# A change to a kernel

A Trainium2 kernel in raw Bass. Each change is traced through the code before it is run; then its result is given, and at the end why.

## The inputs

From the reference program:

~~~python
kernel_name = 'mk_conv_seq_d1_conv_nchw256_r4_8aa79f'
~~~

The reference program's inputs, by name, type and shape:

~~~text
x: float32 [16, 64, 16, 16]
L0_conv_norm1_g: float32 [64]
L0_conv_norm1_b: float32 [64]
L0_conv_in_w: float32 [192, 64]
L0_conv_in_b: float32 [192]
L0_conv_out_w: float32 [64, 64]
L0_conv_out_b: float32 [64]
L0_conv_proj_w: float32 [64, 64]
L0_conv_proj_b: float32 [64]
L0_conv_norm2_g: float32 [64]
L0_conv_norm2_b: float32 [64]
L0_conv_fc1_w: float32 [256, 64]
L0_conv_fc1_b: float32 [256]
L0_conv_fc2_w: float32 [64, 256]
L0_conv_fc2_b: float32 [64]
~~~

## The kernel

This version passes the check below.

~~~python
from contextlib import ExitStack
import numpy as np
import concourse.bass as bass
from concourse import mybir
F32 = mybir.dt.float32
F32R = mybir.dt.float32r
ALU = mybir.AluOpType
ACT = mybir.ActivationFunctionType
AX = mybir.AxisListType
B, C, HH, WW = 16, 64, 16, 16
WIN, SHIFT = 8, 4
HEADS = 8
D = C // HEADS
HIDDEN = 4 * C
EPS = 1e-6
P = 128
TOK = HH * WW
TILES = B // 2
L = WIN * WIN
BLK = TOK // P
GRP = BLK * 2
SLOTS = 4
RG = SLOTS * D
M2 = HIDDEN // P
STEP = 2 * TOK
STEPS = TILES // 2
ALL = TILES * TOK
QB = 4
VB = 5
AHEAD = 3
NV = 10
B1, BQK, QS, BV, OUTB, PROJB, B2, FC2B, FC1B = 0, 1, 2, 3, 4, 5, 6, 7, 8
E_VEC = 0
E_SEL = E_VEC + NV
E_SPREAD = E_SEL + 8
E_ONES = E_SPREAD + 16
E_SLOT = E_ONES + 2
E_ROW = E_SLOT + SLOTS
E_G1 = E_ROW + 2
E_IN = E_G1 + 2
EARLY = E_IN + 3 * C
LATE = HIDDEN + M2 * C + 2 * P + C
def swin_block_kernel(nc, x_tok_d, x_ch_d, early_d, ident_d, late_d, out_d):
    ctx = ExitStack()
    with ctx:
        def sb(name, shape, dtype=F32):
            return ctx.enter_context(nc.sbuf_tensor(name, shape, dtype))
        def bank(name, n=1):
            return ctx.enter_context(nc.psum_tensor(name, [P, n, 512], F32))
        def sem(name):
            return ctx.enter_context(nc.semaphore(name))
        x_tok = sb("x_tok", [P, ALL])
        x_ch = sb("x_ch", [P, ALL])
        early = sb("early", [P, EARLY])
        ident_sb = sb("ident_sb", [P, P])
        ident = ident_sb[:]
        late = sb("late", [P, LATE])
        vec = early[:, E_VEC:E_VEC + NV]
        sel8 = early[:, E_SEL:E_SEL + 8]
        spread16 = early[:, E_SPREAD:E_SPREAD + 16]
        ones2 = early[:, E_ONES:E_ONES + 2]
        slot_mask = early[:, E_SLOT:E_SLOT + SLOTS]
        row_mask = early[:, E_ROW:E_ROW + 2]
        g1 = early[:, E_G1:E_G1 + 1]
        g2 = early[:, E_G1 + 1:E_G1 + 2]
        w_in_t = early[:, E_IN:EARLY]
        w_fc1_t = late[:, 0:HIDDEN]
        w_fc2_t = late[:, HIDDEN:HIDDEN + M2 * C]
        w_v_x = late[0:C, HIDDEN + M2 * C:HIDDEN + M2 * C + P]
        out_w_x = late[0:C, HIDDEN + M2 * C + P:HIDDEN + M2 * C + 2 * P]
        proj_w_t = late[0:C, HIDDEN + M2 * C + 2 * P:LATE]
        mean_w = sb("mean_w", [C, P])
        w_scaled = sb("w_scaled", [P, 3 * C])
        w_qkv = sb("w_qkv", [P, 3 * C])
        b_qk = sb("b_qk", [P, 1])
        b_v = sb("b_v", [P, 1])
        w_out = sb("w_out", [P, 2, C])
        b_out = sb("b_out", [P, 1])
        w_fc1_s = sb("w_fc1_s", [P, HIDDEN])
        w_fc1 = sb("w_fc1", [P, HIDDEN])
        b_fc1 = sb("b_fc1", [P, M2])
        minus_sel = sb("minus_sel", [P, 4, 2, L], F32R)
        zeros = sb("zeros", [P, P])
        stats1 = sb("stats1", [P, 2, GRP, 6])
        mv1 = sb("mv1", [P, 2, GRP, 2])
        var1 = sb("var1", [P, 2, GRP])
        rstd1 = sb("rstd1", [P, 2, GRP])
        minus_half = sb("minus_half", [P, GRP])
        xhat = sb("xhat", [P, 2, TOK])
        xn = sb("xn", [P, 2, TOK])
        qk = sb("qk", [P, QB, 2, TOK])
        masked = sb("masked", [P, QB, SLOTS, 2, TOK])
        vz = sb("vz", [P, VB, 2, BLK, HEADS, 4 * D])
        row_max = sb("row_max", [P, 32])
        max_t = sb("max_t", [P, 32])
        max_x = sb("max_x", [P, 2, 512], F32R)
        probs = sb("probs", [P, 2, 1024])
        sums = sb("sums", [P, 16, 32])
        recip = sb("recip", [P, 16, 2])
        attn_tok = sb("attn_tok", [P, 16, 16])
        attn = sb("attn", [P, TOK])
        y_all = sb("y_all", [P, ALL])
        y_sq = sb("y_sq", [P, TOK])
        y_mean = sb("y_mean", [P, BLK, 2])
        y_msq = sb("y_msq", [P, BLK, 2])
        y_var = sb("y_var", [P, BLK, 2])
        rstd2 = sb("rstd2", [P, 2, BLK, 2])
        z_all = sb("z_all", [P, ALL])
        hidden = sb("hidden", [P, 2, M2, 2, STEP])
        result = sb("result", [P, 2, STEP])
        ps_s = bank("ps_s", 2)
        ps_t = bank("ps_t", 2)
        ps_m = bank("ps_m", 2)
        ps_u = bank("ps_u")
        ps_o = bank("ps_o")
        early_loaded = sem("early_loaded")
        ident_loaded = sem("ident_loaded")
        late_loaded = sem("late_loaded")
        xch_loaded = sem("xch_loaded")
        zeros_set = sem("zeros_set")
        half_set = sem("half_set")
        mean_w_set = sem("mean_w_set")
        masked_zeroed = [sem(f"masked_zeroed{i}") for i in range(QB)]
        vz_zeroed = sem("vz_zeroed")
        vz_zeroed_act = sem("vz_zeroed_act")
        vz_zeroed_dve = sem("vz_zeroed_dve")
        vz_set = sem("vz_set")
        bias_product_done = sem("bias_product_done")
        b_qk_made = sem("b_qk_made")
        w_in_scaled = sem("w_in_scaled")
        w_in_mean_done = sem("w_in_mean_done")
        w_qkv_made = sem("w_qkv_made")
        minus_sel_made = sem("minus_sel_made")
        late_products_done = sem("late_products_done")
        late_weights_made = sem("late_weights_made")
        w_fc1_scaled = sem("w_fc1_scaled")
        w_fc1_mean_done = sem("w_fc1_mean_done")
        w_fc1_made = sem("w_fc1_made")
        x_stats_done = sem("x_stats_done")
        x_moments_done = sem("x_moments_done")
        x_var_done = sem("x_var_done")
        x_rstd_done = sem("x_rstd_done")
        x_scaled = sem("x_scaled")
        x_transposed = sem("x_transposed")
        xn_copied = sem("xn_copied")
        qk_projected = sem("qk_projected")
        v_projected = sem("v_projected")
        qk_first_copied = sem("qk_first_copied")
        qk_copied = sem("qk_copied")
        v_copied = sem("v_copied")
        k_masked_dve = sem("k_masked_dve")
        k_masked_act = sem("k_masked_act")
        k_masked = [sem(f"k_masked{i}") for i in range(QB)]
        q_masked = [sem(f"q_masked{i}") for i in range(QB)]
        scores_done = sem("scores_done")
        max_found = sem("max_found")
        max_transposed = sem("max_transposed")
        max_spread = sem("max_spread")
        scores_shifted = sem("scores_shifted")
        probs_done = sem("probs_done")
        values_weighed = sem("values_weighed")
        sums_transposed = sem("sums_transposed")
        recip_done = sem("recip_done")
        attn_scaled = sem("attn_scaled")
        attn_done = sem("attn_done")
        out_projected = sem("out_projected")
        y_done = sem("y_done")
        y_squared = sem("y_squared")
        y_summed = sem("y_summed")
        y_mean_done = sem("y_mean_done")
        y_msq_done = sem("y_msq_done")
        y_var_done = sem("y_var_done")
        y_rstd_done = sem("y_rstd_done")
        y_rstd_spread = sem("y_rstd_spread")
        z_done = sem("z_done")
        fc1_done = sem("fc1_done")
        gelu_done = sem("gelu_done")
        fc2_done = sem("fc2_done")
        result_done = sem("result_done")
        xtok_loaded = [sem(f"xtok_loaded{i}") for i in range(4)]
        stored = [sem(f"stored{s}") for s in range(STEPS)]
        XTOK = [(0, 1), (1, 2), (2, 4), (4, 8)]
        def xtok_load(k):
            return next(i for i, (a, b) in enumerate(XTOK) if a <= k < b)
        def tile_ok(k):
            return 0 <= k < TILES
        def tokens(k):
            return slice(k * TOK, (k + 1) * TOK)
        def score_bank(k, w):
            return ps_t if k == 0 and w == 1 else ps_s
        def store_parts(s):
            return [(0, STEP // 2), (STEP // 2, STEP)] if s == STEPS - 1 else [(0, STEP)]
        def spread_bank(k):
            if k < TILES - 3:
                return ps_m[:, 1, :]
            return (ps_m, ps_u, ps_o)[k - TILES + 3][:, 0, :]
        def fc1_bank(s, m):
            return (ps_s, ps_t, ps_m)[(2 * s + m) % 3]
        def fc2_bank(s, a=0):
            return ps_o if s == 2 else ps_m if a else ps_u
        block = ctx.enter_context(nc.Block())
        @block.sync
        def _(sp):
            def mask_heads(k, dst, src, done, heads=SLOTS):
                b = k % QB
                sp.wait_ge(qk_copied, k + 1)
                if k < QB:
                    sp.wait_ge(masked_zeroed[k], 1)
                else:
                    sp.wait_ge(scores_shifted, 2 * (k - QB) + 2)
                for h in range(heads):
                    sp.dma_start(masked[dst + h:dst + C:SLOTS, b, h], qk[src + h:src + C:SLOTS, b]).then_inc(done, 16)
            for i, (a, b) in enumerate(XTOK[:2]):
                sp.dma_start(x_tok[:, a * TOK:b * TOK], x_tok_d[:, a * TOK:b * TOK]).then_inc(xtok_loaded[i], 16)
            mask_heads(0, C, 0, q_masked[0])
            for k in range(1, TILES):
                mask_heads(k, 0, C, k_masked[k % QB], 2 if k == 1 else SLOTS)
                mask_heads(k, C, 0, q_masked[k % QB])
            for s in range(STEPS):
                for i, (a, b) in enumerate(store_parts(s)):
                    sp.wait_ge(result_done, s + 1 + i)
                    sp.dma_start(out_d[:, s * STEP + a:s * STEP + b], result[:, s % 2, a:b]).then_inc(stored[s], 16)
            for s in range(STEPS):
                sp.wait_ge(stored[s], 16 * len(store_parts(s)))
        @block.tensor
        def _(pe):
            def warm_up(products, ps=ps_t):
                for _ in range(products):
                    nc.tensor.matmul(ps[:, 0, 0:P], zeros[:], zeros[:], start=True, stop=True)
            def x_transpose(k):
                pe.wait_ge(x_scaled, k + 1)
                if k == 0:
                    pe.wait_ge(ident_loaded, 16)
                if k >= 1:
                    pe.wait_ge(v_copied, 2 * k)
                for n in range(BLK):
                    ins = nc.tensor.transpose(ps_m[:, 0, n * P:(n + 1) * P],
                                              xhat[:, k % 2, n * P:(n + 1) * P], ident)
                ins.then_inc(x_transposed, 1)
            def project_qk(k):
                pe.wait_ge(xn_copied, k + 1)
                if k >= 2 * AHEAD + 1:
                    pe.wait_ge(z_done, k - 2 * AHEAD)
                for w in range(2):
                    r = slice(C * w, C * w + C)
                    for s in range(2):
                        ins = nc.tensor.matmul(ps_m[C * s:C * s + C, w, 0:TOK], w_qkv[r, C * s:C * s + C],
                                               xn[r, k % 2, :], start=True, stop=True, tile_position=(C * w, C * s))
                ins.then_inc(qk_projected, 1)
            def project_v(k):
                if k == 0:
                    pe.wait_ge(qk_copied, 1)
                for n in range(BLK):
                    for w in range(2):
                        r = slice(C * w, C * w + C)
                        for u in range(2):
                            t = slice((2 * n + u) * L, (2 * n + u + 1) * L)
                            ins = nc.tensor.matmul(ps_m[C * u:C * u + C, w, TOK + n * C:TOK + (n + 1) * C],
                                                   xn[r, k % 2, t], w_qkv[r, 2 * C:3 * C],
                                                   start=True, stop=True, tile_position=(C * w, C * u))
                ins.then_inc(v_projected, 1)
            def project_qkv(k):
                project_qk(k)
                project_v(k)
            def score_unit(ps, base, stationary, k, w, n, g, u):
                b = k % QB
                r = base + RG * g
                t = slice((2 * n + u) * L, (2 * n + u + 1) * L)
                return nc.tensor.matmul(ps[L * u:L * u + L, g, n * TOK:(n + 1) * TOK], qk[r:r + RG, b, w, t],
                                        masked[r:r + RG, b, :, w, t], start=(n == 0), stop=True,
                                        skip_group_check=True, tile_position=(r, L * u))
            def scores_ready(k, w):
                if k == 0:
                    pe.wait_ge(k_masked_dve, w + 1)
                    pe.wait_ge(k_masked_act, w + 1)
                elif w == 0:
                    pe.wait_ge(k_masked[k % QB], 64 * (k // QB) + (0, 32, 64, 64)[k % QB])
                if k == 1 and w == 0:
                    pe.wait_ge(k_masked_dve, 3)
                if k >= 1:
                    pe.wait_ge(max_found, 2 * k + w)
            def scores_t_ready(k, w):
                if w == 0:
                    pe.wait_ge(q_masked[k % QB], 64 * (k // QB) + 64)
                if k + w == 0:
                    pe.wait_ge(max_found, 2)
                if k + w >= 1:
                    pe.wait_ge(probs_done, 2 * k + w)
            def scores(k, w):
                scores_ready(k, w)
                for n in range(BLK):
                    for g in range(2):
                        for u in range(2):
                            ins = score_unit(score_bank(k, w), 0, qk, k, w, n, g, u)
                ins.then_inc(scores_done, 1)
            def scores_both(k, w, j, v):
                scores_ready(k, w)
                scores_t_ready(j, v)
                for n in range(BLK):
                    for g in range(2):
                        for u in range(2):
                            ins = score_unit(ps_s, 0, qk, k, w, n, g, u)
                    if n == BLK - 1:
                        ins.then_inc(scores_done, 1)
                    for g in range(2):
                        for u in range(2):
                            score_unit(ps_t, C, qk, j, v, n, g, u)
            def scores_t(j, w):
                scores_t_ready(j, w)
                for n in range(BLK):
                    for g in range(2):
                        for u in range(2):
                            score_unit(ps_t, C, qk, j, w, n, g, u)
            def shift_scores(k, w):
                if w == 0:
                    pe.wait_ge(max_spread, k + 1)
                if k + w == 0:
                    pe.wait_ge(minus_sel_made, 1)
                for g in range(2):
                    ins = nc.tensor.matmul(ps_t[:, g, :], minus_sel[:, 2 * w + g].rearrange("q u j -> q (u j)"),
                                           max_x[:, k % 2, :], start=False, stop=True, skip_group_check=True)
                ins.then_inc(scores_shifted, 1)
            def weigh_values(k, w):
                pe.wait_ge(probs_done, 2 * k + w + 1)
                if w == 0:
                    pe.wait_ge(v_copied, 2 * k + 2)
                    if k >= 1:
                        pe.wait_ge(sums_transposed, k)
                    if k in (0, VB - 1):
                        pe.wait_ge(vz_set, 4 if k else 2)
                u5 = ps_u[:, 0, :].rearrange("q (w n e g i) -> q w n e g i", w=2, n=BLK, e=2, g=2)
                for g in range(2):
                    for n in range(BLK):
                        for h in range(SLOTS):
                            c = ((g * BLK + n) * SLOTS + h) * L
                            ins = nc.tensor.matmul(u5[32 * h:32 * h + 32, w, n, :, g, :],
                                                   vz[:, k % VB, w, n, SLOTS * g + h, :], probs[:, w, c:c + L],
                                                   start=True, stop=True, tile_position=(0, 32 * h))
                ins.then_inc(values_weighed, 1)
            def project_out(k):
                pe.wait_ge(attn_done, k + 1)
                if k == 0:
                    pe.wait_ge(late_weights_made, 6)
                    pe.wait_ge(w_fc1_made, 1)
                if k >= 1:
                    pe.wait_ge(y_var_done, k)
                o4 = ps_o[:, 0, 0:TOK].rearrange("q (n u i) -> q n u i", n=BLK, u=2)
                for u in range(2):
                    for j in range(4):
                        w, c = j // 2, 32 * (j % 2)
                        ins = nc.tensor.matmul(o4[32 * j:32 * j + 32, :, u, :], w_out[:, u, c:c + 32],
                                               attn[:, w * P:(w + 1) * P], start=True, stop=True, tile_position=(0, 32 * j))
                ins.then_inc(out_projected, 1)
            def y_sum(k):
                pe.wait_ge(y_done, k + 1)
                pe.wait_ge(y_squared, k + 1)
                for n in range(BLK):
                    for s in range(2):
                        for j in range(4):
                            c = n * P + 32 * j
                            src = y_sq[:, c:c + 32] if s else y_all[:, k * TOK + c:k * TOK + c + 32]
                            ins = nc.tensor.matmul(ps_o[32 * j:32 * j + 32, 0, 4 * n + 2 * s:4 * n + 2 * s + 2], src, ones2,
                                                   start=True, stop=True, tile_position=(0, 32 * j))
                ins.then_inc(y_summed, 1)
            def y_spread(k):
                pe.wait_ge(y_rstd_done, k + 1)
                if k < TILES - 3:
                    pe.wait_ge(v_copied, 2 * min(k + 2 * AHEAD + 1, TILES))
                elif k == TILES - 2:
                    pe.wait_ge(sums_transposed, TILES)
                elif k == TILES - 1:
                    pe.wait_ge(y_var_done, TILES)
                for n in range(BLK):
                    for j in range(4):
                        ins = nc.tensor.matmul(spread_bank(k)[32 * j:32 * j + 32, n * P:(n + 1) * P],
                                               rstd2[:, k % 2, n, j // 2:j // 2 + 1].to_broadcast([P, 32]), ident,
                                               start=True, stop=True, tile_position=(0, 32 * j))
                ins.then_inc(y_rstd_spread, 1)
            def fc1(s, m):
                i = 2 * s + m
                pe.wait_ge(z_done, max(2 * s + 2, TILES - 2 if i == 2 else 0))
                if i == 0:
                    pe.wait_ge(w_fc1_made, 1)
                if i == 1:
                    pe.wait_ge(probs_done, 2 * TILES)
                if i >= 3:
                    pe.wait_ge(gelu_done, i - 2)
                for w in range(2):
                    r = slice(C * w, C * w + C)
                    ins = nc.tensor.matmul(fc1_bank(s, m)[:, w, :], w_fc1[r, m * P:(m + 1) * P],
                                           z_all[r, s * STEP:(s + 1) * STEP],
                                           start=True, stop=True, tile_position=(C * w, 0))
                ins.then_inc(fc1_done, 1)
            def fc2(s):
                pe.wait_ge(gelu_done, 2 * s + 2)
                if s == 0:
                    pe.wait_ge(z_done, TILES - 1)
                if s == 1:
                    pe.wait_ge(result_done, 1)
                if s == STEPS - 1:
                    pe.wait_ge(result_done, 2)
                for a, b in store_parts(s):
                    for m in range(M2):
                        for w in range(2):
                            ins = nc.tensor.matmul(fc2_bank(s, a)[C * w:C * w + C, 0, a:b], w_fc2_t[:, m * C:(m + 1) * C],
                                                   hidden[:, s % 2, m, w, a:b], start=(m == 0), stop=(m == M2 - 1),
                                                   tile_position=(0, C * w), skip_group_check=True)
                    ins.then_inc(fc2_done, 1)
            def late_products():
                pe.wait_ge(late_loaded, 16)
                pe.wait_ge(b_qk_made, 1)
                nc.tensor.matmul(ps_o[:, 0, 0:C], out_w_x, proj_w_t, start=True, stop=True)
                for w in range(2):
                    nc.tensor.matmul(ps_o[C * w:C * w + C, 0, C:C + 1], proj_w_t, vec[0:C, OUTB:OUTB + 1],
                                     start=True, stop=True)
                for m in range(M2):
                    nc.tensor.matmul(ps_o[:, 0, C + 1 + m:C + 2 + m], w_fc1_t[0:C, m * P:(m + 1) * P],
                                     vec[0:C, B2:B2 + 1], start=True, stop=True)
                nc.tensor.matmul(ps_o[:, 0, C + 3:C + 4], w_v_x, vec[0:C, B1:B1 + 1],
                                 start=True, stop=True).then_inc(late_products_done, 1)
            def fc1_mean():
                pe.wait_ge(w_fc1_scaled, 1)
                nc.tensor.matmul(ps_o[:, 0, TOK:2 * TOK], mean_w[:], w_fc1_s[0:C, :],
                                 start=True, stop=True).then_inc(w_fc1_mean_done, 1)
            def bias_of_v():
                pe.wait_ge(late_weights_made, 5)
                for w in range(2):
                    ins = nc.tensor.matmul(ps_o[C * w:C * w + C, 0, C + 4:C + 5], w_out[:, 0, :], b_v[:],
                                           start=True, stop=True)
                ins.then_inc(late_products_done, 1)
            def first_slot():
                scores_t(0, 0)
                shift_scores(0, 0)
                x_transpose(2)
                warm_up(2, ps_u)
                project_qkv(2)
                late_products()
                warm_up(2, ps_u)
                scores_both(1, 0, 0, 1)
                shift_scores(0, 1)
                x_transpose(3)
                weigh_values(0, 0)
                scores(1, 1)
                project_qkv(3)
                fc1_mean()
                bias_of_v()
            def slot(t):
                more = tile_ok(t + 1)
                if more:
                    scores_both(t + 1, 0, t, 0)
                else:
                    scores_t(t, 0)
                if t == 1:
                    x_transpose(AHEAD + 1)
                shift_scores(t, 0)
                if t == 1:
                    weigh_values(0, 1)
                if tile_ok(t + AHEAD):
                    project_qkv(t + AHEAD)
                if t >= 2:
                    weigh_values(t - 1, 1)
                    y_sum(t - 2)
                if more:
                    scores_both(t + 1, 1, t, 1)
                else:
                    scores_t(t, 1)
                shift_scores(t, 1)
                if tile_ok(t + AHEAD + 1):
                    x_transpose(t + AHEAD + 1)
                weigh_values(t, 0)
                if not more:
                    fc1(0, 0)
                    weigh_values(t, 1)
                project_out(t - 1)
                if t >= AHEAD:
                    y_spread(t - AHEAD)
                if not more:
                    y_spread(TILES - 3)
            pe.wait_ge(zeros_set, 1)
            warm_up(8)
            pe.wait_ge(early_loaded, 16)
            nc.tensor.matmul(ps_o[:, 0, 0:1], w_in_t[0:C, 0:2 * C], vec[0:C, B1:B1 + 1],
                             start=True, stop=True).then_inc(bias_product_done, 1)
            warm_up(3)
            pe.wait_ge(mean_w_set, 1)
            pe.wait_ge(w_in_scaled, 1)
            nc.tensor.matmul(ps_u[:, 0, 0:3 * C], mean_w[:], w_scaled[0:C, :],
                             start=True, stop=True).then_inc(w_in_mean_done, 1)
            warm_up(1)
            x_transpose(0)
            warm_up(2)
            pe.wait_ge(w_qkv_made, 1)
            project_qk(0)
            warm_up(4)
            project_v(0)
            warm_up(2)
            scores(0, 0)
            x_transpose(1)
            scores(0, 1)
            project_qkv(1)
            warm_up(2, ps_u)
            first_slot()
            for t in range(1, TILES):
                slot(t)
            fc1(0, 1)
            y_sum(TILES - 2)
            fc1(1, 0)
            project_out(TILES - 1)
            fc1(1, 1)
            y_spread(TILES - 2)
            y_sum(TILES - 1)
            fc2(0)
            y_spread(TILES - 1)
            fc1(2, 0)
            fc1(2, 1)
            fc2(1)
            fc1(3, 0)
            fc1(3, 1)
            fc2(2)
            fc2(3)
        @block.vector
        def _(dve):
            def groups(ap):
                return ap.rearrange("q (n c) -> q n c", n=GRP)
            def ln1_stats(k):
                b = k % 2
                dve.wait_ge(xtok_loaded[xtok_load(k)], 16)
                if k >= 2:
                    dve.wait_ge(x_var_done, k - 1)
                for n in range(GRP):
                    c = k * TOK + n * C
                    nc.vector.bn_stats(stats1[:, b, n, :], x_tok[:, c:c + C]).then_inc(x_stats_done, 1)
                dve.wait_ge(x_stats_done, GRP * k + GRP)
                for n in range(GRP):
                    ins = nc.vector.bn_aggr(mv1[:, b, n, :], stats1[:, b, n, :])
                ins.then_inc(x_moments_done, 1)
            def find_max(k, w):
                dve.wait_ge(scores_done, 2 * k + w + 1)
                if k >= 1:
                    dve.wait_ge(max_transposed, k)
                nc.vector.tensor_reduce(row_max[:, 16 * w:16 * w + 16],
                                        score_bank(k, w)[:].rearrange("q g (h j) -> q (g h) j", j=L),
                                        axis=AX.X, op=ALU.max).then_inc(max_found, 1)
            def transpose_max(k):
                dve.wait_ge(max_found, 2 * k + 2)
                if k >= 1:
                    dve.wait_ge(max_spread, k)
                nc.vector.transpose(max_t[:], row_max[:]).then_inc(max_transposed, 1)
            def normalise(k):
                dve.wait_ge(values_weighed, 2 * k + 2)
                if k >= 1:
                    dve.wait_ge(attn_scaled, k)
                nc.vector.transpose(sums[:].rearrange("q n r -> q (n r)"), ps_u[:, 0, :]).then_inc(sums_transposed, 1)
                dve.wait_ge(sums_transposed, k + 1)
                nc.vector.reciprocal(recip[:], sums[:, :, 2 * D:2 * D + 2]).then_inc(recip_done, 1)
                dve.wait_ge(recip_done, k + 1)
                if k >= 1:
                    dve.wait_ge(attn_done, k)
                nc.vector.tensor_tensor(attn_tok[:].rearrange("q n (u d) -> q n u d", u=2),
                                        sums[:, :, 0:2 * D].rearrange("q n (u d) -> q n u d", u=2),
                                        recip[:].unsqueeze(3).to_broadcast([P, 16, 2, D]),
                                        op=ALU.mult).then_inc(attn_scaled, 1)
                dve.wait_ge(attn_scaled, k + 1)
                if k >= 1:
                    dve.wait_ge(out_projected, k)
                nc.vector.transpose(attn[:], attn_tok[:].rearrange("q n e -> q (n e)")).then_inc(attn_done, 1)
            def residual(k):
                dve.wait_ge(out_projected, k + 1)
                if k == 0:
                    dve.wait_ge(xch_loaded, 16)
                    dve.wait_ge(late_weights_made, 6)
                nc.vector.scalar_tensor_tensor(y_all[:, tokens(k)], ps_o[:, 0, 0:TOK], b_out[:, 0:1], x_ch[:, tokens(k)],
                                               op0=ALU.add, op1=ALU.add).then_inc(y_done, 1)
            def ln2_var(k):
                o = ps_o[:, 0, 0:8].rearrange("q (n s w) -> q n s w", n=BLK, s=2)
                dve.wait_ge(y_summed, k + 1)
                if k >= TILES - 2:
                    dve.wait_ge(y_var_done, k)
                    nc.vector.tensor_copy(y_mean[:], o[:, :, 0, :]).then_inc(y_mean_done, 1)
                    dve.wait_ge(y_mean_done, k - TILES + 3)
                    nc.vector.tensor_tensor(y_msq[:], y_mean[:], y_mean[:], op=ALU.mult).then_inc(y_msq_done, 1)
                dve.wait_ge(y_msq_done, k + 1)
                if k >= 1:
                    dve.wait_ge(y_rstd_done, k)
                nc.vector.scalar_tensor_tensor(y_var[:], o[:, :, 1, :], EPS, y_msq[:],
                                               op0=ALU.add, op1=ALU.subtract).then_inc(y_var_done, 1)
            def ln2_scale(k):
                dve.wait_ge(y_rstd_spread, k + 1)
                nc.vector.tensor_tensor(z_all[:, tokens(k)], y_all[:, tokens(k)], spread_bank(k)[:, 0:TOK],
                                        op=ALU.mult).then_inc(z_done, 1)
            def mask_k_first(w):
                if w == 0:
                    dve.wait_ge(qk_first_copied, 1)
                else:
                    dve.wait_ge(qk_copied, 1)
                for h in range(3):
                    ins = nc.vector.tensor_scalar(masked[0:C, 0, h, w], qk[C:P, 0, w], slot_mask[C:P, h:h + 1], None,
                                                  op0=ALU.mult)
                ins.then_inc(k_masked_dve, 1)
            def late_weights():
                dve.wait_ge(late_products_done, 1)
                for u in range(2):
                    nc.vector.tensor_scalar(w_out[:, u, :], ps_o[:, 0, 0:C], row_mask[:, u:u + 1], None,
                                            op0=ALU.mult).then_inc(late_weights_made, 1)
                nc.vector.tensor_tensor(b_fc1[:], ps_o[:, 0, C + 1:C + 1 + M2], vec[:, FC1B:FC1B + M2],
                                        op=ALU.add).then_inc(late_weights_made, 1)
                nc.vector.tensor_tensor(b_out[:], ps_o[:, 0, C:C + 1], vec[:, PROJB:PROJB + 1],
                                        op=ALU.add).then_inc(late_weights_made, 1)
                nc.vector.tensor_tensor(b_v[:], ps_o[:, 0, C + 3:C + 4], vec[:, BV:BV + 1],
                                        op=ALU.add).then_inc(late_weights_made, 1)
                nc.vector.tensor_scalar(w_fc1_s[:], w_fc1_t, g2, None, op0=ALU.mult).then_inc(w_fc1_scaled, 1)
            def late_bias():
                dve.wait_ge(late_weights_made, 5)
                dve.wait_ge(late_products_done, 2)
                nc.vector.tensor_tensor(b_out[:], b_out[:], ps_o[:, 0, C + 4:C + 5], op=ALU.add).then_inc(late_weights_made, 1)
                dve.wait_ge(w_fc1_mean_done, 1)
                dve.wait_ge(w_fc1_scaled, 1)
                nc.vector.tensor_tensor(w_fc1[:], w_fc1_s[:], ps_o[:, 0, TOK:2 * TOK],
                                        op=ALU.subtract).then_inc(w_fc1_made, 1)
            def set_ones(first, last):
                v = vz[:, first:last].rearrange("q b w n h e -> q (b w n h) e")
                for u in range(2):
                    nc.vector.memset(v[L * u:L * u + L, :, 2 * D + u:2 * D + u + 1], 1.0).then_inc(vz_set, 1)
            def spread_max_dve(k):
                dve.wait_ge(max_transposed, k + 1)
                nc.vector.tensor_tensor(max_x[:, k, :].rearrange("q (n i) -> q n i", n=16),
                                        max_t[:].unsqueeze(1).to_broadcast([P, 16, 32]),
                                        spread16.unsqueeze(2).to_broadcast([P, 16, 32]),
                                        op=ALU.mult).then_inc(max_spread, 1)
            def mask_k_second():
                dve.wait_ge(qk_copied, 2)
                dve.wait_ge(masked_zeroed[1], 1)
                for h in (2, 3):
                    ins = nc.vector.tensor_scalar(masked[0:C, 1, h], qk[C:P, 1], slot_mask[C:P, h:h + 1], None,
                                                  op0=ALU.mult)
                ins.then_inc(k_masked_dve, 1)
            def finish(s):
                dve.wait_ge(y_done, 2 * s + 2)
                if s >= 2:
                    dve.wait_ge(stored[s - 2], 16)
                for i, (a, b) in enumerate(store_parts(s)):
                    dve.wait_ge(fc2_done, s + 1 + i)
                    nc.vector.scalar_tensor_tensor(result[:, s % 2, a:b], fc2_bank(s, a)[:, 0, a:b], vec[:, FC2B:FC2B + 1],
                                                   y_all[:, s * STEP + a:s * STEP + b],
                                                   op0=ALU.add, op1=ALU.add).then_inc(result_done, 1)
            def slot(t):
                if tile_ok(t + 1):
                    find_max(t + 1, 0)
                if t == 0:
                    late_weights()
                elif tile_ok(t + AHEAD + 2):
                    ln1_stats(t + AHEAD + 2)
                if tile_ok(t - 1):
                    normalise(t - 1)
                if tile_ok(t - 2):
                    ln2_var(t - 2)
                if tile_ok(t + 1):
                    find_max(t + 1, 1)
                    transpose_max(t + 1)
                if t == 0:
                    spread_max_dve(1)
                    ln1_stats(AHEAD + 2)
                    late_bias()
                    dve.wait_ge(vz_zeroed, 2)
                    set_ones(VB - 1, VB)
                if tile_ok(t - 1):
                    residual(t - 1)
                if tile_ok(t - AHEAD):
                    ln2_scale(t - AHEAD)
            nc.vector.memset(zeros[:], 0.0).then_inc(zeros_set, 1)
            nc.vector.memset(mean_w[:], 1.0 / C).then_inc(mean_w_set, 1)
            nc.vector.memset(masked[:, 0].rearrange("q h w t -> q (h w t)"), 0.0).then_inc(masked_zeroed[0], 1)
            nc.vector.memset(vz[:, 1].rearrange("q w n h e -> q (w n h e)"), 0.0).then_inc(vz_zeroed_dve, 1)
            ln1_stats(0)
            dve.wait_ge(early_loaded, 16)
            nc.vector.tensor_scalar(w_scaled[:, 0:C], w_in_t[:, 0:C], g1, float(D) ** -0.5,
                                    op0=ALU.mult, op1=ALU.mult)
            nc.vector.tensor_scalar(w_scaled[:, C:3 * C], w_in_t[:, C:3 * C], g1, None,
                                    op0=ALU.mult).then_inc(w_in_scaled, 1)
            ln1_stats(1)
            dve.wait_ge(w_in_mean_done, 1)
            dve.wait_ge(w_in_scaled, 1)
            nc.vector.tensor_tensor(w_qkv[:], w_scaled[:], ps_u[:, 0, 0:3 * C], op=ALU.subtract).then_inc(w_qkv_made, 1)
            dve.wait_ge(bias_product_done, 1)
            nc.vector.tensor_scalar(b_qk[:], ps_o[:, 0, 0:1], vec[:, BQK:BQK + 1], vec[:, QS:QS + 1],
                                    op0=ALU.add, op1=ALU.mult).then_inc(b_qk_made, 1)
            ln1_stats(2)
            mask_k_first(0)
            mask_k_first(1)
            find_max(0, 0)
            find_max(0, 1)
            transpose_max(0)
            spread_max_dve(0)
            mask_k_second()
            ln1_stats(3)
            dve.wait_ge(vz_zeroed, 1)
            dve.wait_ge(vz_zeroed_dve, 1)
            dve.wait_ge(vz_zeroed_act, 2)
            set_ones(0, VB - 1)
            ln1_stats(4)
            for t in range(TILES):
                slot(t)
            ln2_scale(TILES - 3)
            normalise(TILES - 1)
            ln2_var(TILES - 2)
            residual(TILES - 1)
            ln2_scale(TILES - 2)
            ln2_var(TILES - 1)
            finish(0)
            ln2_scale(TILES - 1)
            finish(1)
            finish(2)
            finish(3)
        @block.scalar
        def _(act):
            def copy_xn(k):
                act.wait_ge(x_transposed, k + 1)
                if k >= 2:
                    act.wait_ge(v_projected, k - 1)
                nc.scalar.activation(xn[:, k % 2, :], ps_m[:, 0, 0:TOK], ACT.Copy).then_inc(xn_copied, 1)
            def copy_qk(k):
                act.wait_ge(v_projected, k + 1)
                if k >= QB:
                    act.wait_ge(scores_shifted, 2 * (k - QB) + 2)
                nc.scalar.activation(qk[:, k % QB], ps_m[:, :, 0:TOK], ACT.Identity,
                                     bias=b_qk[:, 0:1]).then_inc(qk_copied, 1)
            def copy_qk_first():
                act.wait_ge(qk_projected, 1)
                act.wait_ge(b_qk_made, 1)
                for w in range(2):
                    nc.scalar.activation(qk[:, 0, w], ps_m[:, w, 0:TOK], ACT.Identity,
                                         bias=b_qk[:, 0:1]).then_inc(qk_copied if w else qk_first_copied, 1)
            def copy_v(k):
                act.wait_ge(v_projected, k + 1)
                if k in (0, VB - 1):
                    act.wait_ge(vz_zeroed, 2 if k else 1)
                elif k == 1:
                    act.wait_ge(vz_zeroed_dve, 1)
                elif k < VB:
                    act.wait_ge(vz_zeroed_act, k - 1)
                if k >= VB:
                    act.wait_ge(values_weighed, 2 * (k - VB) + 2)
                for u in range(2):
                    r = slice(L * u, L * u + L)
                    nc.scalar.activation(
                        vz[r, k % VB, :, :, :, D * u:D * u + D].rearrange("q w n h d -> q w (n h) d"),
                        ps_m[r, :, TOK:TOK + P].rearrange("q w (m d) -> q w m d", d=D),
                        ACT.Copy).then_inc(v_copied, 1)
            def exponentiate(k, w):
                act.wait_ge(scores_shifted, 2 * k + w + 1)
                if k >= 1:
                    act.wait_ge(values_weighed, 2 * (k - 1) + w + 1)
                nc.scalar.activation(probs[:, w, :], ps_t[:].rearrange("q g c -> q (g c)"), ACT.Exp).then_inc(probs_done, 1)
            def square_y(k):
                act.wait_ge(y_done, k + 1)
                if k >= 1:
                    act.wait_ge(y_summed, k)
                nc.scalar.activation(y_sq[:], y_all[:, tokens(k)], ACT.Square).then_inc(y_squared, 1)
            def mask_k_first():
                act.wait_ge(qk_copied, 1)
                act.wait_ge(masked_zeroed[0], 1)
                for w in range(2):
                    nc.scalar.activation(masked[0:C, 0, 3, w], qk[C:P, 0, w], ACT.Copy,
                                         scale=slot_mask[C:P, 3:4]).then_inc(k_masked_act, 1)
            def square_mean(k):
                act.wait_ge(y_summed, k + 1)
                if k >= 1:
                    act.wait_ge(y_var_done, k)
                nc.scalar.activation(y_msq[:], ps_o[:, 0, 0:8].rearrange("q (n s w) -> q n s w", n=BLK, s=2)[:, :, 0, :],
                                     ACT.Square).then_inc(y_msq_done, 1)
            def gelu(s, m):
                act.wait_ge(fc1_done, 2 * s + m + 1)
                if s == 0 and m == 0:
                    act.wait_ge(late_weights_made, 3)
                if s >= 2:
                    act.wait_ge(fc2_done, s - 1)
                nc.scalar.activation(hidden[:, s % 2, m], fc1_bank(s, m)[:], ACT.Gelu,
                                     bias=b_fc1[:, m:m + 1]).then_inc(gelu_done, 1)
            def slot(t):
                exponentiate(t, 0)
                if tile_ok(t + AHEAD):
                    copy_qk(t + AHEAD)
                    copy_v(t + AHEAD)
                if tile_ok(t - 2):
                    square_mean(t - 2)
                exponentiate(t, 1)
                if tile_ok(t + AHEAD + 1):
                    copy_xn(t + AHEAD + 1)
                if tile_ok(t - 1) and tile_ok(t + 1):
                    square_y(t - 1)
            act.dma_start(early[:], early_d).then_inc(early_loaded, 16)
            act.dma_start(ident_sb[:], ident_d).then_inc(ident_loaded, 16)
            for i, (a, b) in enumerate(XTOK[2:], 2):
                act.dma_start(x_tok[:, a * TOK:b * TOK], x_tok_d[:, a * TOK:b * TOK]).then_inc(xtok_loaded[i], 16)
                if i == 2:
                    act.dma_start(late[:], late_d).then_inc(late_loaded, 16)
            act.dma_start(x_ch[:], x_ch_d).then_inc(xch_loaded, 16)
            act.wait_ge(early_loaded, 16)
            nc.scalar.activation(minus_sel[:].rearrange("q a u j -> q (a u) j"), sel8.unsqueeze(2).to_broadcast([P, 8, L]),
                                 ACT.Copy).then_inc(minus_sel_made, 1)
            act.wait_ge(zeros_set, 1)
            for b in (2, 3):
                nc.scalar.activation(vz[:, b].rearrange("q w n h e -> q (w n h e)"), zeros[:, 0:1].to_broadcast([P, 1024]),
                                     ACT.Copy).then_inc(vz_zeroed_act, 1)
            copy_xn(0)
            copy_qk_first()
            mask_k_first()
            copy_v(0)
            copy_xn(1)
            copy_qk(1)
            copy_v(1)
            copy_xn(2)
            exponentiate(0, 0)
            copy_qk(2)
            copy_v(2)
            exponentiate(0, 1)
            copy_xn(3)
            copy_qk(3)
            copy_v(3)
            copy_xn(4)
            for t in range(1, TILES):
                slot(t)
            gelu(0, 0)
            square_y(TILES - 2)
            gelu(0, 1)
            gelu(1, 0)
            square_y(TILES - 1)
            gelu(1, 1)
            for s in range(2, STEPS):
                for m in range(M2):
                    gelu(s, m)
        @block.gpsimd
        def _(pool):
            def groups(ap):
                return ap.rearrange("q (n c) -> q n c", n=GRP)
            def ln1_rstd(k):
                b = k % 2
                pool.wait_ge(x_moments_done, k + 1)
                nc.gpsimd.tensor_scalar(var1[:, b, :], mv1[:, b, :, 1], 1.0, EPS,
                                        op0=ALU.mult, op1=ALU.add).then_inc(x_var_done, 1)
                pool.wait_ge(x_var_done, k + 1)
                nc.gpsimd.tensor_tensor(rstd1[:, b, :], var1[:, b, :], minus_half[:], op=ALU.pow).then_inc(x_rstd_done, 1)
            def ln1_scale(k):
                b = k % 2
                pool.wait_ge(x_rstd_done, k + 1)
                if k >= 2:
                    pool.wait_ge(x_transposed, k - 1)
                nc.gpsimd.tensor_tensor(groups(xhat[:, b, :]), groups(x_tok[:, tokens(k)]),
                                        rstd1[:, b, :].unsqueeze(2).to_broadcast([P, GRP, C]),
                                        op=ALU.mult).then_inc(x_scaled, 1)
            def spread_max(k):
                pool.wait_ge(max_transposed, k + 1)
                if k >= 2:
                    pool.wait_ge(scores_shifted, 2 * (k - 2) + 2)
                nc.gpsimd.tensor_tensor(max_x[:, k % 2, :].rearrange("q (n i) -> q n i", n=16),
                                        max_t[:].unsqueeze(1).to_broadcast([P, 16, 32]),
                                        spread16.unsqueeze(2).to_broadcast([P, 16, 32]),
                                        op=ALU.mult).then_inc(max_spread, 1)
            def ln2_rstd(k):
                pool.wait_ge(y_var_done, k + 1)
                if k >= 2:
                    pool.wait_ge(y_rstd_spread, k - 1)
                nc.gpsimd.tensor_tensor(rstd2[:, k % 2].rearrange("q n w -> q (n w)"), y_var[:].rearrange("q n w -> q (n w)"),
                                        minus_half[:], op=ALU.pow).then_inc(y_rstd_done, 1)
            def zero_values(b):
                nc.gpsimd.memset(vz[:, b].rearrange("q w n h e -> q (w n h e)"), 0.0).then_inc(vz_zeroed, 1)
            def slot(t):
                if tile_ok(t + AHEAD + 2):
                    ln1_rstd(t + AHEAD + 2)
                    ln1_scale(t + AHEAD + 2)
                if tile_ok(t - 2):
                    ln2_rstd(t - 2)
                if t >= 1 and tile_ok(t + 1):
                    spread_max(t + 1)
            def zero_masked(b):
                nc.gpsimd.memset(masked[:, b].rearrange("q h w t -> q (h w t)"), 0.0).then_inc(masked_zeroed[b], 1)
            nc.gpsimd.memset(minus_half[:], -0.5).then_inc(half_set, 1)
            zero_masked(1)
            zero_masked(2)
            zero_values(0)
            pool.wait_ge(half_set, 1)
            for k in range(2):
                ln1_rstd(k)
                ln1_scale(k)
            pool.wait_ge(early_loaded, 16)
            ln1_rstd(2)
            ln1_scale(2)
            pool.wait_ge(max_found, 1)
            zero_masked(3)
            ln1_rstd(3)
            ln1_scale(3)
            zero_values(VB - 1)
            ln1_rstd(4)
            ln1_scale(4)
            for t in range(TILES):
                slot(t)
            ln2_rstd(TILES - 2)
            ln2_rstd(TILES - 1)
def kernel(**inputs):
    import concourse.bacc as bacc
    from concourse.bass_utils import run_bass_kernel_spmd
    a = {k.replace("L0_conv_", ""): np.asarray(v) for k, v in inputs.items()}
    f = a["x"].dtype
    xr = np.roll(a["x"], (-SHIFT, -SHIFT), (2, 3)).reshape(2, TILES, C, HH // WIN, WIN, WW // WIN, WIN)
    x_ch = xr.transpose(0, 2, 1, 3, 5, 4, 6).reshape(P, ALL)
    x_tok = xr.transpose(5, 4, 6, 1, 3, 0, 2).reshape(P, ALL)
    q = np.arange(P)
    ident = np.eye(P, dtype=f)
    row_ch = (q // D // 2 % 2 * SLOTS + q // 32) * D + q % D
    qk_ch = (q % C // 32 * SLOTS + q % SLOTS) * D + q % 32 // SLOTS
    slot_mask = np.zeros((P, SLOTS), f)
    slot_mask[q, q % SLOTS] = 1
    in_w = np.concatenate([a["in_w"][qk_ch[:C]], a["in_w"][C + qk_ch[:C]], a["in_w"][2 * C:]], 0)
    sel8 = np.zeros((P, 4, 2), f)
    sel8[q, q % 32 // 8, q // L] = -1
    spread16 = np.zeros((P, 8, 2), f)
    spread16[q, q % 8, q // 32 % 2] = 1
    ones2 = np.zeros((P, 2), f)
    ones2[q, q // C] = 1.0 / C
    row_mask = np.zeros((P, 2), f)
    row_mask[q, q // D % 2] = 1
    def twice(v):
        return np.concatenate([v, v], 0)
    in_b = a["in_b"]
    q_scale = np.where(q < C, float(D) ** -0.5, 1.0).astype(f)
    vecs = np.stack([twice(a["norm1_b"]), np.concatenate([in_b[:C][qk_ch[:C]], in_b[C:2 * C][qk_ch[:C]]]), q_scale, in_b[2 * C:][row_ch],
                     twice(a["out_b"]), twice(a["proj_b"]), twice(a["norm2_b"]),
                     twice(a["fc2_b"]), a["fc1_b"][:P], a["fc1_b"][P:]], 1)
    early = np.concatenate([vecs, sel8.reshape(P, 8), spread16.reshape(P, 16), ones2, slot_mask, row_mask,
                            twice(a["norm1_g"])[:, None], twice(a["norm2_g"])[:, None], twice(in_w.T)], 1)
    late = np.concatenate([twice(a["fc1_w"].T),
                           a["fc2_w"].T.reshape(M2, P, C).transpose(1, 0, 2).reshape(P, M2 * C),
                           twice(a["in_w"][2 * C:].T[:, row_ch]), twice(a["out_w"][:, row_ch]),
                           twice(a["proj_w"].T)], 1)
    nc = bacc.Bacc("TRN2", target_bir_lowering=False, num_devices=1)
    arrays, args = {}, []
    for name, v in (("x_tok_d", x_tok), ("x_ch_d", x_ch), ("early_d", early), ("ident_d", ident), ("late_d", late)):
        arrays[name] = np.ascontiguousarray(v)
        args.append(nc.dram_tensor(name, v.shape, mybir.dt.from_np(v.dtype), kind="ExternalInput").ap())
    args.append(nc.dram_tensor("out_d", (P, ALL), F32, kind="ExternalOutput").ap())
    swin_block_kernel(nc, *args)
    r = run_bass_kernel_spmd(nc, [arrays], core_ids=[0])
    out = np.asarray(r.results[0]["out_d"]).reshape(2, C, TILES, HH // WIN, WW // WIN, WIN, WIN)
    out = out.transpose(0, 2, 1, 3, 5, 4, 6).reshape(B, C, HH, WW)
    return np.roll(out, (SHIFT, SHIFT), (2, 3))
~~~

## The check

Each version is built for the chip and then run in the instruction-level simulator with its race detector on. The run must end, and the outputs must be finite and agree with the reference within bounds. A version can fail by a data race, a semaphore race, a deadlock, NaN or inf, wrong values, a read of memory that it has not written, or a refusal by the build. The simulator fills memory that was never written with NaN and refuses most reads of bytes that still belong to an earlier tile. The race detector takes semaphore waits and drains, with what follows from them, as order. Queue order serves between TensorE's matmuls and transposes, except in the row-tile case below; on another engine it does not order a compute instruction's write after an earlier compute instruction's read, whatever the distance. It also counts as data races, when nothing orders them, two engines on one PSUM bank and 32-partition quadrant, reads included; two matmuls from different row tiles of one tiling mode into one bank and quadrant; and two Pool instructions in which different Q7 cores both read or both write the same 16 partitions, the cores being counted from each operand's start partition. A wait on an engine's compute instruction covers its earlier compute instructions. Most reads of SBUF or PSUM bytes last written under another tensor's name are refused, padding included.

## Change 1, to the kernel above

~~~diff
--- before.py
+++ after.py
@@ -104,7 +104,8 @@
         y_mean = sb("y_mean", [P, BLK, 2])
         y_msq = sb("y_msq", [P, BLK, 2])
         y_var = sb("y_var", [P, BLK, 2])
-        rstd2 = sb("rstd2", [P, 2, BLK, 2])
+        rstd2 = sb("rstd2", [P, BLK, 2])
+        rstd2_x = sb("rstd2_x", [P, 2, BLK, P])
         z_all = sb("z_all", [P, ALL])
         hidden = sb("hidden", [P, 2, M2, 2, STEP])
         result = sb("result", [P, 2, STEP])
@@ -171,6 +172,7 @@
         y_msq_done = sem("y_msq_done")
         y_var_done = sem("y_var_done")
         y_rstd_done = sem("y_rstd_done")
+        y_rstd_wide = sem("y_rstd_wide")
         y_rstd_spread = sem("y_rstd_spread")
         z_done = sem("z_done")
         fc1_done = sem("fc1_done")
@@ -363,18 +365,17 @@
                                                    start=True, stop=True, tile_position=(0, 32 * j))
                 ins.then_inc(y_summed, 1)
             def y_spread(k):
-                pe.wait_ge(y_rstd_done, k + 1)
+                pe.wait_ge(y_rstd_wide, k + 1)
                 if k < TILES - 3:
                     pe.wait_ge(v_copied, 2 * min(k + 2 * AHEAD + 1, TILES))
+                    if k >= 1:
+                        pe.wait_ge(z_done, k)
                 elif k == TILES - 2:
                     pe.wait_ge(sums_transposed, TILES)
                 elif k == TILES - 1:
                     pe.wait_ge(y_var_done, TILES)
                 for n in range(BLK):
-                    for j in range(4):
-                        ins = nc.tensor.matmul(spread_bank(k)[32 * j:32 * j + 32, n * P:(n + 1) * P],
-                                               rstd2[:, k % 2, n, j // 2:j // 2 + 1].to_broadcast([P, 32]), ident,
-                                               start=True, stop=True, tile_position=(0, 32 * j))
+                    ins = nc.tensor.transpose(spread_bank(k)[:, n * P:(n + 1) * P], rstd2_x[:, k % 2, n, :], ident)
                 ins.then_inc(y_rstd_spread, 1)
             def fc1(s, m):
                 i = 2 * s + m
@@ -467,13 +468,13 @@
                 shift_scores(t, 1)
                 if tile_ok(t + AHEAD + 1):
                     x_transpose(t + AHEAD + 1)
+                if t >= AHEAD:
+                    y_spread(t - AHEAD)
                 weigh_values(t, 0)
                 if not more:
                     fc1(0, 0)
                     weigh_values(t, 1)
                 project_out(t - 1)
-                if t >= AHEAD:
-                    y_spread(t - AHEAD)
                 if not more:
                     y_spread(TILES - 3)
             pe.wait_ge(zeros_set, 1)
@@ -858,10 +859,17 @@
                                         op=ALU.mult).then_inc(max_spread, 1)
             def ln2_rstd(k):
                 pool.wait_ge(y_var_done, k + 1)
+                if k >= 1:
+                    pool.wait_ge(y_rstd_wide, k)
+                nc.gpsimd.tensor_tensor(rstd2[:].rearrange("q n w -> q (n w)"), y_var[:].rearrange("q n w -> q (n w)"),
+                                        minus_half[:], op=ALU.pow).then_inc(y_rstd_done, 1)
+            def ln2_widen(k):
+                pool.wait_ge(y_rstd_done, k + 1)
                 if k >= 2:
                     pool.wait_ge(y_rstd_spread, k - 1)
-                nc.gpsimd.tensor_tensor(rstd2[:, k % 2].rearrange("q n w -> q (n w)"), y_var[:].rearrange("q n w -> q (n w)"),
-                                        minus_half[:], op=ALU.pow).then_inc(y_rstd_done, 1)
+                nc.gpsimd.tensor_scalar(rstd2_x[:, k % 2].rearrange("q n (w c) -> q n w c", w=2),
+                                        rstd2[:].unsqueeze(3).to_broadcast([P, BLK, 2, C]), 1.0, None,
+                                        op0=ALU.mult).then_inc(y_rstd_wide, 1)
             def zero_values(b):
                 nc.gpsimd.memset(vz[:, b].rearrange("q w n h e -> q (w n h e)"), 0.0).then_inc(vz_zeroed, 1)
             def slot(t):
@@ -872,6 +880,8 @@
                     ln2_rstd(t - 2)
                 if t >= 1 and tile_ok(t + 1):
                     spread_max(t + 1)
+                if tile_ok(t - 2):
+                    ln2_widen(t - 2)
             def zero_masked(b):
                 nc.gpsimd.memset(masked[:, b].rearrange("q h w t -> q (h w t)"), 0.0).then_inc(masked_zeroed[b], 1)
             nc.gpsimd.memset(minus_half[:], -0.5).then_inc(half_set, 1)
@@ -894,8 +904,9 @@
             ln1_scale(4)
             for t in range(TILES):
                 slot(t)
-            ln2_rstd(TILES - 2)
-            ln2_rstd(TILES - 1)
+            for k in (TILES - 2, TILES - 1):
+                ln2_rstd(k)
+                ln2_widen(k)
 def kernel(**inputs):
     import concourse.bacc as bacc
     from concourse.bass_utils import run_bass_kernel_spmd
~~~

### Trace

1. The diff, hunk by hunk.
 - `rstd2` shrinks to `[P, BLK, 2]`; a new `rstd2_x` `[P, 2, BLK, P]` fp32 appears.
 - New semaphore `y_rstd_wide`.
 - `y_spread` waits on `y_rstd_wide` instead of `y_rstd_done`. For k < 5 and k >= 1 it also waits `z_done >= k`. Its eight matmuls become two transposes into `spread_bank(k)`.
 - PE `slot`: `y_spread(t - AHEAD)` moves ahead of `weigh_values(t, 0)`.
 - Pool: `ln2_rstd` writes the single `rstd2` after `y_rstd_wide >= k`; new `ln2_widen` writes `rstd2_x[:, k % 2]`.
 - Pool `slot`: `ln2_widen(t - 2)` goes after `spread_max`.
 - Pool tail: rstd and widen alternate for k = 6, 7.

2. Space. `rstd2_x` costs 2·2·128·4 = 2048 bytes per partition and `rstd2` gives back 16. The large tensors (`masked` 32 KiB, `vz` 20 KiB, `hidden` 16 KiB, four or five of 8 KiB and the rest) bring the full list to 37621 words, or 150484 bytes, far under about 208 KiB. One more semaphore is also small against the 256 on the core, of which some are reserved.

3. Values. Old output: row 32j+a, column nP+i equals `rstd2[i, n, j//2]`, since `ident` selects q = i. New output: row c, column nP+i equals `rstd2_x[i, k%2, n, c]`. The widen writes `"q n (w c) -> q n w c"` with w=2, c=64 from `rstd2[:].unsqueeze(3)`, so entry c holds `rstd2[i, n, c//64]`. Row 32j+a has c//64 = j//2. The two layouts agree on all 128 rows, and `ln2_scale` reads columns 0:256, all of them written.

4. Operand legality. The transpose takes fp32 `[128,128]` SBUF input, fp32 `ident` and a 128-column fp32 PSUM slice, as `x_transpose` does; the bank limit is 512 columns. `ident_loaded` was awaited in `x_transpose(0)`. The Pool `tensor_scalar` has SBUF operands only, an immediate 1.0, and input shape [128,2,2,64] with a stride-0 last dimension; the output has the same shape, with three free dimensions whose first two also merge. The Pool PSUM ban is untouched.

5. Does a transpose disturb an accumulation? It may clear written-bits of the whole bank. Its banks are `ps_m` 1 (k=0..4), `ps_m` 0 (k=5), `ps_u` (k=6), `ps_o` (k=7). Accumulating groups live in `ps_t` (scores plus shift) and in the `fc2` banks. `fc2(0)` starts in `ps_u` only after `y_spread(6)` and `z_done >= 7`. `fc2(2)` in `ps_o` comes after `y_spread(7)`. No open group shares a bank.

6. Pool buffers by hand.
 - k=0: rstd waits `y_var_done >= 1`, writes `rstd2`, `y_rstd_done`=1; widen waits 1, writes slot 0, `y_rstd_wide`=1.
 - k=1: rstd waits `y_rstd_wide >= 1`, so the earlier widen has finished reading; widen writes slot 1, first use.
 - k=2: widen waits `y_rstd_spread >= 1`, so `y_spread(0)` has finished with slot 0.
 - k=7: rstd waits `y_rstd_wide >= 7`; widen waits `y_rstd_spread >= 6`, so `y_spread(5)` has finished with slot 1.
 Both reuse hazards and the read-after-write are closed by completion semaphores, which the Trainium skill's GPSIMD page asks for at a read-after-write where cores could differ; here every operand also starts at partition 0.

7. `y_var` reuse: `ln2_var(k)` waits `y_rstd_done >= k`, and that increment still sits on the instruction reading `y_var`. The old `y_rstd_spread` wait moved from rstd to widen; `rstd2` is no longer read by PE, so nothing is left open.

8. Bank `ps_m` 1 after the move. Formerly `project_out(t-1)` waited `attn_done >= t`, which followed `ln2_scale(t-4)` on Vector. With `y_spread` now earlier, is `ln2_scale(k-1)` still finished before the overwrite? For k=1..4 the added `z_done >= k` says so. For k=0 no `ln2_scale` has run. Scalar readers: k=0 waits `v_copied >= 14`, covering copies of tile 6, the last projected tile at slot 3; k=1..4 wait 16, covering tile 7. The next PE writer, `project_qk(7)` in slot 4, waits `z_done >= 1`, covering the read of spread 0. `copy_xn(7)` reads bank 0, another bank.

9. `y_spread(5)` has no extra wait and writes `ps_m` bank 0. Its readers were Scalar copies through tile 7, covered by the `v_copied >= 16` which `y_spread(4)` already waited earlier on the PE queue. `ln2_scale(4)` may be reading meanwhile, but in bank 1. Then `fc1(1,0)` takes both banks after `z_done >= 6`.

10. `y_spread(6)` in `ps_u` waits `sums_transposed >= 8`, after the last `weigh_values`. `y_spread(7)` in `ps_o` waits `y_var_done >= 8`, covering `residual(7)` and `ln2_var(7)` on Vector; Scalar's last `ps_o` read, `square_mean(5)`, precedes `y_var_done` 6.

11. Does the earlier position make a cycle? Slot 3: `y_spread(0)` needs `y_rstd_wide` 1, from Pool slot 2, which needs `ln2_var(0)` in Vector slot 2 and `y_sum(0)` in PE slot 2. It also needs `copy_v(6)`, which needs `values_weighed >= 4`, given by `weigh_values(1, 1)` in PE slot 2, and `exponentiate(3, 0)`, which needs `values_weighed >= 5` from slot 2.
 Slot 4: `z_done >= 1` is `ln2_scale(0)`, Vector slot 3, fed by `y_spread(0)` and by `project_out(2)` in PE slot 3 through `residual(2)`; `x_transpose` in slot 3 is past. Slot 7: `y_spread(4)` needs `y_rstd_wide` 5 from Pool slot 6 and `z_done` 4 from Vector slot 6, whose chain ends with `project_out(5)` in PE slot 6. None needs `weigh_values(t, 0)` of its own slot.

12. Pool slot t: widen(t-2) needs `y_rstd_spread >= t-3`, from `y_spread(t-4)` in PE slot t-1, and `spread_max(t+1)` before it needs only `transpose_max(t+1)` of Vector slot t. That Vector work precedes its `residual` and needs scores issued before `y_spread(t-3)`. Pool slot 7 feeds `y_spread(5)`: `y_sum(5)` was issued earlier in PE slot 7. At the tail, widen(6) needs `y_rstd_spread >= 5` and widen(7) needs 6, both issued before their consumers. No cycle shows.

13. Tiling modes: old `y_spread` used all 128 rows with 32-column tiles; the new one uses the full array. No row-tile pair in one bank arises, and neighbours in `ps_m` 1 are separated by the copy and `z_done` waits.

14. Weighing. `y_rstd_wide`, `y_rstd_spread` and `y_rstd_done` each have one incrementing engine, so no wait can be met by another's increments. The riskiest access is the earlier overwrite of `ps_m` bank 1 while `ln2_scale(k-1)` may read it; `pe.wait_ge(z_done, k)` closes that. The forecast is a pass, with small residual doubt about the broadcast Pool operand.

Verdict before the run: it passes the check (chance of passing: 91 in 100).

### Result

The version passed the check. It also gave the right result on a Trainium2 chip.

## Why change 1 passed

A near version failed with a data race:

~~~text
PsumBankConflict: PSUM bank conflict (core 0): PE WRITE(ps_m) and the earlier DVE READ(ps_m) both use PSUM bank 5, partitions 0-31, and nothing orders them: the earlier instruction is DVE instruction #157 and engine PE is only synchronized with DVE instructions through #156.
Prior Instruction I-1601 : DVE TensorTensor wait:S[y_rstd_spread]>=4 out=[dt.float32@z_all_set+768:[[2048, 128], [1, 256]]] in=[dt.float32@y_all_set+768:[[2048, 128], [1, 256]], dt.float32@ps_m_set+512:[[1024, 128], [1, 256]]] op=AluOpType.mult  update:S[z_done]++1
[cut]
~~~

From that version to this one:

~~~diff
--- before.py
+++ after.py
@@ -369,4 +369,6 @@
                 if k < TILES - 3:
                     pe.wait_ge(v_copied, 2 * min(k + 2 * AHEAD + 1, TILES))
+                    if k >= 1:
+                        pe.wait_ge(z_done, k)
                 elif k == TILES - 2:
                     pe.wait_ge(sums_transposed, TILES)
~~~

The move puts `y_spread(t - AHEAD)` before `project_out(t - 1)`. For k < 5 it writes bank 1 of `ps_m`, which `ln2_scale(k-1)` reads. In the passing kernel `pe.wait_ge(attn_done, k + 1)` in `project_out` stood in front. `normalise(t-1)` follows `ln2_scale(t-4)` on Vector, so that wait covered the read. Now `pe.wait_ge(z_done, k)` covers it.

The near version lacks only that wait. The message's reader waits `y_rstd_spread` >= 4 and writes `z_all` from 768 = 3·256, so it is `ln2_scale(3)`. Bank 5 is `ps_m` bank 1. The PE write is not identified by id; it is likely `y_spread(4)` in slot 7.

Slots 4 to 6 had cover anyway: `scores_both(t + 1, 1, t, 1)` waits `max_found` >= 2t+3, and that `find_max` follows `ln2_scale(t-4)`. Slot 7 takes the `scores_t` branch, which lacks this wait. Its `y_sum(5)` waits `y_done` >= 6, reaching `residual(5)`, likely #156, just before #157. So the new wait matters at k = 4.

The rule, one PSUM bank and quadrant for two engines only with order between them, is in the check, the message and the Trainium skill's PSUM page.

The trace in hindsight. The forecast was right. Step 8 decided it, naming the overwritten bank, the lost `attn_done` cover and the added `z_done` wait; it did not note that only k = 4 lacked other cover.

Step 2 is false at "four or five of 8 KiB": there are six, `x_tok`, `x_ch`, `qk`, `probs`, `y_all` and `z_all`. Its total of 37621 words, 150484 bytes, is right.

Step 12 is false at "needs only `transpose_max(t+1)`": `spread_max(t+1)` also waits `scores_shifted` >= 2t, met by `shift_scores(t-1, 1)` of the earlier slot, so no cycle follows.

The pass settles the doubt about the broadcast Pool operand for the build and simulator; the correct chip run settles it for that run.

To carry over. When a PSUM write moves ahead of another instruction on its engine, list the waits it used to follow and check the last trips separately, since waits inside branches such as `if more` vanish there while the bank's reader remains.
